# A change to a kernel

A Trainium2 kernel in raw Bass. Each change is traced through the code before it is run; then its result is given, and at the end why.

## The kernel

This version passes the check below. Parts that the changes do not touch are left out, as marked.

~~~python
from contextlib import ExitStack, contextmanager
import numpy as np
import concourse.bass as bass
from concourse import mybir
ALU = mybir.AluOpType
ACT = mybir.ActivationFunctionType
F32 = mybir.dt.float32
BF16 = mybir.dt.bfloat16
I32 = mybir.dt.int32
I16 = mybir.dt.int16
AX_X = mybir.AxisListType.X
P = 128
F = 128
TG = 4
# ... lines 15 to 17 left out
UNROLL = 4
PEEL = 8
# ... lines 20 to 22 left out
NGA = 8
SETTLE = 32
# ... lines 25 to 30 stand in the diff
    def behind(self, n):
        return Step(self.i, self.c - n, self.unroll)
    def at(self, lag):
        return self.i * self.unroll + (self.c - lag)
    def use(self, slots, lag):
        return self.i * (self.unroll // slots) + (self.c - lag) // slots
    def slot(self, slots, lag):
        return (self.c - lag) % slots
    def live(self, lag, n, start=0):
        return not isinstance(self.i, int) or start <= self.c - lag < n
def run_steps(eng, n, tail, body, unroll=UNROLL, peel=PEEL):
    for c in range(peel):
        body(Step(0, c, unroll))
    with eng.Fori(0, (n - peel) // unroll) as i:
        for k in range(unroll):
# ... lines 46 to 59 stand in the diff
def apart(eng, s_gate):
    eng.sem_inc(s_gate, 1)
class Chain:
    def __init__(self, eng, sem):
        self.eng, self.sem, self.n = eng, sem, 0
    def __call__(self, instruction):
        instruction.then_inc(self.sem, 1)
        self.n += 1
        self.eng.wait_ge(self.sem, self.n)
class Graph:
    def __init__(self, nc, ctx, N, E):
        self.N, self.E = N, E
        self.NBLK = -(-N // P)
        self.NBX = self.NBLK + 1
        self.NG = -(-(-(-E // GE)) // (2 * UNROLL)) * (2 * UNROLL)
# ... lines 75 to 83 left out
        fits = UNITS * (self.NG - UNIT_LAG) - self.NBX
        self.NA = fits // (UNITS + 2) // UNROLL * UNROLL
        self.NTA = self.NA * TG
        self.NMAIN = self.NA * GE // UNIT
# ... lines 88 to 93 stand in the diff
        assert self.NBX <= self.NFIX <= P and self.NMAIN <= 512 and self.NA >= 16
        self.acc_dram = [nc.dram_tensor(f"acc_dram{j}", [self.NACC, F], F32).ap() for j in range(TG)]
        self.split_dram = nc.dram_tensor("split_dram", [self.NBX * P, 3 * F], BF16).ap()
# ... lines 97 to 101 left out
        def sb(name, shape, dt=F32):
            return ctx.enter_context(nc.sbuf_tensor(name, shape, dt))
        self.s_got = [nc.alloc_semaphore(f"c_got{k}") for k in range(NGA)]
        self.gate = nc.alloc_semaphore("gate")
        NBX, NT, NG = self.NBX, self.NT, self.NG
        self.xs = sb("xs", [P, NBX, F])
        self.rstd = sb("rstd", [P, NBX])
        self.shift = sb("shift", [P, NBX])
# ... lines 110 to 116 left out
        self.base = sb("base", [P, NG], I32)
# ... lines 118 to 122 left out
        self.nid_res = sb("nid_res", [P, NG])
# ... lines 124 to 132 left out
        self.ones3 = sb("ones3", [P, P], BF16)
# ... lines 134 to 146 left out
        def sb(name, shape, dt=F32):
            return ctx.enter_context(nc.sbuf_tensor(name, shape, dt))
# ... lines 149 to 172 left out
def if_own(eng, g, own_program, other_program):
    own = eng.value_load(g.ctl[0:1, 0:1], min_val=0, max_val=1)
    with eng.If(own):
        own_program()
    with eng.Else():
        other_program()
# ... lines 179 to 198 left out
def add_window(nc, dve, g, sums, window, s_pass, s_sum, entry, number, start=0):
# ... lines 200 to 202 left out
    for mask, at in ((g.mask_hi, b), (g.mask_lo, b + 1)):
        to = sums[:, bass.ds(at, 1), :].rearrange("p a r -> p (a r)")
        nc.vector.scalar_tensor_tensor(to, window, mask[:, bass.ds(entry, 1)], to, ALU.mult, ALU.add).then_inc(s_sum, 1)
def norm_stats(nc, chain, g, bn, tmp, at):
# ... lines 207 to 211 left out
    chain(nc.vector.scalar_tensor_tensor(g.rstd[:, at], g.rstd[:, at], 1.0 / F, tmp[:, at], ALU.mult, ALU.add))
    chain(nc.vector.tensor_tensor(g.shift[:, at], mean_e, mean_o, ALU.add))
def norm_scale(nc, chain, g, at):
    chain(nc.vector.reciprocal(g.rstd[:, at], g.rstd[:, at]))
# ... lines 216 to 223 stand in the diff
    LAG = 2
    PART = NCH // 3
    WIDE = (QP - 1) // 32 * 32
    PIECES = 3 if WIDE else 2
    bounds = [0, PART * CB, 2 * PART * CB, NBX]
    NTA, NMAIN, NFIX = g.NTA, g.NMAIN, g.NFIX
    DIG = 16
    LOW = 8
    SLAB = P
    slabs = [(c, min(SLAB, NTA - c)) for c in range(0, NTA, SLAB)]
    BIG = float(1 << 20)
    with ExitStack() as ctx:
        def sb(name, shape, dt=F32):
            return ctx.enter_context(nc.sbuf_tensor(name, shape, dt))
        def sem(name):
            return nc.alloc_semaphore(name)
# ... lines 240 to 246 left out
        span_b = sb("span_b", [P, 2, NG])
        first_i = sb("first_i", [P, NG], I32)
        first = first_i[:, :].bitcast(F32)
# ... lines 250 to 256 stand in the diff
        part_i = sb("part_i", [P, 1], I32)
        iota_i = sb("iota_i", [P, R], I32)
        pow2_i = sb("pow2_i", [P, 1], I32)
# ... lines 260 to 272 left out
        before = sb("before", [P, P])
# ... lines 274 to 277 left out
        end = sb("end", [P, 1])
# ... lines 279 to 306 left out
        s_iota = sem("p_iota")
# ... lines 308 to 316 left out
        s_norm = sem("p_norm")
# ... lines 318 to 323 left out
        s_split_out = [sem(f"p_split_out{k}") for k in range(NSP)]
# ... lines 325 to 329 left out
        def _(sp):
# ... lines 331 to 339 left out
            def store(c):
                k = c % NSP
                sp.wait_ge(s_part3, c + 1)
                sp.dma_start(g.split_dram[c * CB * P:(c + 1) * CB * P, :].rearrange("(b p) f -> p b f", p=P),
                             split[k][:, :, :, :].rearrange("p b k f -> p b (k f)")).then_inc(s_split_out[k], 16)
# ... lines 345 to 354 left out
            sp.dma_start(span_b[:, :, :], g.span_dram.partition_broadcast(P)).then_inc(s_span_in, 16)
# ... lines 356 to 366 stand in the diff
            pool.wait_ge(s_iota, 1)
            nc.gpsimd.affine_select(out=g.ident[:, :], in_=g.ident[:, :], compare_op=ALU.not_equal, fill=1.0,
                                    base=0, pattern=[[-1, P]], channel_multiplier=1).then_inc(s_iota, 1)
            nc.gpsimd.iota(part_i[:, :], [[0, 1]], base=0, channel_multiplier=1).then_inc(s_iota, 1)
            nc.gpsimd.iota(iota_i[:, :], [[1, R]], base=0, channel_multiplier=0).then_inc(s_iota, 1)
# ... lines 372 to 377 stand in the diff
            for k in range(2):
# ... lines 379 to 386 left out
        def _(act):
            for k in range(3):
                to = min(bounds[k + 1], NBLK - 1)
                act.dma_start(g.xs[:, bounds[k]:to, :], x_main[:, bounds[k]:to, :]).then_inc(s_x[k], 16)
            act.wait_ge(s_pads, 1)
            act.dma_start(g.xs[0:x_rest, NBLK - 1, :], x[(NBLK - 1) * P:N, :]).then_inc(s_x[2], 16)
# ... lines 393 to 396 left out
            for k in range(2):
# ... lines 398 to 400 left out
                act.dma_start(g.biasb[k][:, :], bias[k].partition_broadcast(P)).then_inc(s_weights, 16)
            def columns(turn):
                col = (g.dstcol, g.srccol, g.etcol)[turn]
                for s in range(4):
                    act.wait_ge(s_col_tr, turn * 4 + s + 1)
                    nc.scalar.activation(col[:, :].rearrange("p (q s j) -> p s j q", s=4, j=TG)[:, s],
                                         g.bank[s][:, 0:TG * QP].rearrange("p (j q) -> p j q", j=TG), ACT.Copy).then_inc(s_col, 1)
            def deviation(k):
                rstd = g.rstd[:, bounds[k]:bounds[k + 1]]
                act.wait_ge(s_norm, 2 * k + 1)
                nc.scalar.activation(rstd, rstd, ACT.Sqrt, bias=g.eps[:, 0:1]).then_inc(s_std, 1)
            def second_part(c):
                act.wait_ge(s_rest1, c + 1)
                nc.scalar.activation(split[c % NSP][:, :, 1, :], rest[c % NR][:, :, :], ACT.Copy).then_inc(s_part2, 1)
            def split_chunk(c):
                need(act, s_rest1, c - NH + 1)
                for i in range(c * CB, c * CB + CB):
                    nc.scalar.activation(h[c % NH][:, i - c * CB, :], g.xs[:, i, :], ACT.Relu,
                                         bias=g.shift[:, i:i + 1], scale=g.rstd[:, i:i + 1]).then_inc(s_h, 1)
                act.wait_ge(s_h, c * CB + CB)
                need(act, s_split_out[c % NSP], c // NSP * 16)
                nc.scalar.activation(split[c % NSP][:, :, 0, :], h[c % NH][:, :, :], ACT.Copy).then_inc(s_part1, 1)
                if c >= LAG:
                    second_part(c - LAG)
# ... lines 425 to 443 stand in the diff
                    need(pe, s_col, k * 4 + s - 3)
# ... lines 445 to 461 left out
            pe.wait_ge(s_binned, len(slabs) + 1)
# ... lines 463 to 465 left out
            pe.wait_ge(s_binned, len(slabs) + 2)
            nc.tensor.matmul(g.bank[6][:, 0:P], hist_b, before[:, :], start=True, stop=True)
            nc.tensor.matmul(ends, upto[:, :], hist[:, :], start=True, stop=True).then_inc(s_counted, 1)
            pe.wait_ge(s_binned, len(slabs) + 3)
            nc.tensor.matmul(g.bank[7][:, 0:NMAIN], g.ones3[:, :], ended, start=True, stop=True).then_inc(s_counted, 1)
        @block.vector
        def _(dve):
            chain = Chain(dve, s_chain)
            v = nc.vector
            v.memset(g.xs[:, NBLK - 1:NBX, :], 0.0).then_inc(s_pads, 1)
# ... lines 476 to 481 left out
            def to_floats(k):
                if k == 0:
                    dve.wait_ge(s_parts, 1)
                dve.wait_ge(s_ids[k], 16 * PIECES)
                if k == 1:
                    v.tensor_copy(g.src16[0:QP, 0:EQ].bitcast(I16), ids[k]).then_inc(s_parts, 1)
                    dve.wait_ge(s_parts, 2)
                v.tensor_copy(idf[k], ids[k]).then_inc(s_idf, 1)
            def group_spans():
                by_group = [ap.rearrange("q (s e) -> q s e", s=4) for ap in (idf[0], idt.bitcast(F32))]
                dve.wait_ge(s_idf, 1)
                v.tensor_reduce(span[:, 0, :], by_group[0], AX_X, ALU.min).then_inc(s_span, 1)
                chain(v.scalar_tensor_tensor(by_group[1], by_group[0], float(PAD_DST), by_group[0], ALU.is_lt, ALU.mult))
                v.tensor_reduce(span[:, 1, :], by_group[1], AX_X, ALU.max).then_inc(s_span, 1)
# ... lines 496 to 501 left out
            def moments(k):
                dve.wait_ge(s_x[k], 32 if k == 2 else 16)
                for b in range(bounds[k], bounds[k + 1]):
                    v.bn_stats(bn[:, b, :], g.xs[:, b, :]).then_inc(s_bn, 1)
            def variance(k):
                dve.wait_ge(s_bn, bounds[k + 1])
                norm_stats(nc, chain, g, bn, bn_tmp, slice(bounds[k], bounds[k + 1]))
                v.engine_nop().then_inc(s_norm, 1)
            def scales(k):
                dve.wait_ge(s_std, k + 1)
                norm_scale(nc, chain, g, slice(bounds[k], bounds[k + 1]))
                v.engine_nop().then_inc(s_norm, 1)
            def third_part(c):
                dve.wait_ge(s_part2, c + 1)
                v.tensor_tensor(split[c % NSP][:, :, 2, :], rest[c % NR][:, :, :], split[c % NSP][:, :, 1, :],
                                ALU.subtract).then_inc(s_part3, 1)
            def split_chunks(c0, c1):
                for c in range(c0, c1):
                    need(dve, s_part3, c - NR + 1)
                    dve.wait_ge(s_part1, c + 1)
                    v.tensor_tensor(rest[c % NR][:, :, :], h[c % NH][:, :, :], split[c % NSP][:, :, 0, :],
                                    ALU.subtract).then_inc(s_rest1, 1)
# ... lines 524 to 530 stand in the diff
                chain(v.tensor_copy(first, first_i[:, :]))
                chain(v.tensor_scalar(g.trash_row[:, :], g.part[:, :], float(g.TRASH + 1), None, ALU.add))
# ... lines 533 to 548 left out
            def bin_masks():
                chain(v.tensor_scalar(hist_b.bitcast(I32), bin_i[:, :], 3, None, ALU.arith_shift_right))
                chain(v.tensor_copy(bin_hi[:, :], hist_b.bitcast(I32)))
                chain(v.tensor_scalar(hist_b.bitcast(I32), bin_i[:, :], LOW - 1, None, ALU.bitwise_and))
                chain(v.tensor_copy(bin_lo[:, :], hist_b.bitcast(I32)))
                chain(v.tensor_scalar(agree[:, :], bin_hi[:, 0:DIG // 2 * LOW], part_f[:, 0:1], None, ALU.is_equal))
                chain(v.tensor_scalar(agree_hi[:, :], bin_hi[:, :], part_f[:, 1:2], None, ALU.is_equal))
            def bin_picks():
                for b in range(LOW):
                    chain(v.scalar_tensor_tensor(pick[:, b * P:(b + 1) * P], bin_lo[:, :], float(b), agree_hi[:, :], ALU.is_equal, ALU.mult))
                v.engine_nop().then_inc(s_binned, 1)
# ... lines 560 to 578 left out
            def count_slabs(n0, n1):
                for n in range(n0, min(n1, len(slabs))):
                    c0, count = slabs[n]
                    need(dve, s_counted, n - 1)
                    for to, size, digit in ((one_hi[n % 2], DIG, digits[0]), (one_lo[n % 2], LOW, digits[1])):
                        ins = v.tensor_tensor(to[:, 0:count * size].rearrange("p (c d) -> p c d", d=size),
                                              g.iota_c[:, 0:size, 0].unsqueeze(1).to_broadcast([P, count, size]),
                                              digit[:, c0:c0 + count].unsqueeze(2).to_broadcast([P, count, size]), ALU.is_equal)
                    ins.then_inc(s_binned, 1)
            def bin_sums():
                dve.wait_ge(s_counted, len(slabs))
                chain(v.tensor_tensor(by_bin[:, :], g.bank[5][:, 0:DIG // 2 * LOW], agree[:, :], ALU.mult))
                chain(v.tensor_reduce(sums8[:, :], by_bin[:, :].rearrange("p (i b) -> p b i", b=LOW), AX_X, ALU.add))
            def histogram():
                dve.wait_ge(s_counted, len(slabs) + 1)
                chain(v.tensor_copy(hist[:, :], g.bank[5][:, 64:65]))
                v.tensor_copy(hist_b, hist[:, :].to_broadcast([P, P])).then_inc(s_binned, 1)
            def unit_ends():
                dve.wait_ge(s_counted, len(slabs) + 2)
                chain(v.tensor_copy(end[:, :], g.bank[5][:, 65:66]))
                v.tensor_scalar(ended, so.unit_row[:, 0:NMAIN], end[:, 0:1], None, ALU.is_ge).then_inc(s_binned, 1)
# ... lines 600 to 614 left out
            def main_units():
                dve.wait_ge(s_counted, len(slabs) + 3)
                chain(v.tensor_copy(so.unit_blk[:, 0:NMAIN], g.bank[7][:, 0:NMAIN]))
                chain(v.tensor_scalar(so.unit_off[:, 0:NMAIN], g.bank[7][:, 0:NMAIN], -float(P), None, ALU.mult))
            def duplicates():
                chain(v.tensor_scalar(pow2_i[:, :], g.part[:, :], -float(1 << 23), 190.0 * (1 << 23), ALU.mult, ALU.add))
                chain(v.tensor_copy(g.pow2[:, :].bitcast(I32), pow2_i[:, :]))
                chain(v.tensor_scalar(g.dup_above[:, :], pow2_i[:, :].bitcast(F32), 2.5, None, ALU.mult))
                v.memset(g.cnt[:, :, :], 0.0)
                v.memset(g.zero16[:, :], 0.0)
                v.memset(g.ones3[:, :], 1.0)
                chain(v.memset(g.bias3[:, :], 0.0))
                chain(v.memset(g.coef[0:2, :], 1.0))
                chain(v.memset(g.coef[0:1, :], float(P)))
# ... lines 629 to 636 stand in the diff
            def group_blocks():
                chain(v.tensor_scalar(g.blk[:, :], g.base[:, :], 7, None, ALU.arith_shift_right))
                chain(v.tensor_scalar(off_i[:, :], g.base[:, :], P - 1, None, ALU.bitwise_and))
                chain(v.tensor_copy(blk_f[:, :], g.blk[:, :]))
# ... lines 641 to 649 stand in the diff
                chain(v.tensor_scalar(blk_f[:, :], blk_f[:, :], float(P), g.part[:, 0:1], ALU.mult, ALU.add))
                chain(v.scalar_tensor_tensor(g.nid_res[:, :], g.mask_lo[:, :], float(P), blk_f[:, :], ALU.mult, ALU.add))
                chain(v.tensor_copy(g.ctl[:, :], fits[:, :]))
# ... lines 653 to 685 left out
            split_chunks(6, 8)
            count_slabs(0, 2)
            split_chunks(8, 9)
# ... lines 689 to 735 stand in the diff
    NTO = 4
    NU = 4
    HALF = TG // 2
    with ExitStack() as ctx:
        def sb(name, shape, dt=F32):
            return ctx.enter_context(nc.sbuf_tensor(name, shape, dt))
        def sem(name):
            return nc.alloc_semaphore(name)
        edges = [sb(f"edges{k}", [P, TG, F]) for k in range(NE)]
        rows = [sb(f"rows{k}", [2, GE], BF16) for k in range(NE)]
# ... lines 746 to 751 stand in the diff
        log1p = [sb(f"log1p{k}", [F, GE]) for k in range(2)]
# ... lines 753 to 765 left out
        idx = [sb(f"idx{k}", [P, TG], I32) for k in range(NTO)]
        bank_t, bank_e, bank_h = g.bank[0], g.bank[2], (g.bank[4], g.bank[5])
        bank_z, bank_r = (g.bank[1], g.bank[3]), g.bank[3]
        bank_c, bank_s = g.bank[5:7], g.bank[7]
# ... lines 770 to 775 stand in the diff
        s_unit = [sem(f"f_unit{k}") for k in range(NU)]
# ... lines 777 to 807 left out
        def _(sp):
# ... lines 809 to 826 left out
            def load_window(s):
                k = s.slot(NE, 2)
                need(sp, s_pass, s.at(NE + 1))
                first = sp.value_load(g.base[0:1, bass.ds(s.at(2), 1)], min_val=0, max_val=g.NROWS)
                sp.dma_start(win[k][:, :], g.split_dram[bass.ds(first, P), :]).then_inc(s_win[k], 16)
# ... lines 832 to 837 stand in the diff
                        load_edges(s, s.slot(NE, 0))
                        load_low(s, s.slot(NE, 0))
                    if s.live(2, NA):
                        load_window(s)
# ... lines 842 to 849 stand in the diff
                    if s.live(0, NG, start):
# ... lines 851 to 862 left out
                    if s.live(2, NG, start):
                        if windows.own:
                            load_window(s)
                        else:
                            k = s.slot(NE, 2)
                            with windows.passes(sp) as w:
                                sp.wait_ge(s_hot, windows.number(s.at(2), w) + 1)
                                first = sp.value_load(g.base[0:1, bass.ds(windows.entry(s.at(2), w), 1)], min_val=0, max_val=g.NROWS)
                                sp.dma_start(win[k][:, :], g.split_dram[bass.ds(first, P), :]).then_inc(s_win[k], 16)
# ... lines 872 to 881 left out
                run_span(sp, start, NG - UNROLL, UNROLL + 4, step, peel)
            def own_program():
# ... lines 884 to 889 stand in the diff
                adding(Windows(g, False), 0, PEEL)
            if_own(sp, g, own_program, other_program)
        @block.tensor
        def _(pe):
# ... lines 894 to 913 left out
            def spread(s, windows, two_banks):
# ... lines 915 to 919 left out
                with windows.passes(pe) as w:
                    q = windows.number(s.at(2), w)
                    pe.wait_ge(s_hot, q + 1)
                    pe.wait_ge(s_win[s.slot(NE, 2)], windows.number(s.use(NE, 2), w) * 16 + 16)
# ... lines 924 to 957 left out
            def adding(windows, start, peel):
# ... lines 959 to 992 left out
            def own_program():
# ... lines 994 to 997 left out
        def _(act):
            def edges_turned(s):
                need(act, s_tr, s.at(0) + 1)
                need(act, s_z, s.at(1))
                nc.scalar.activation(edges_t[s.slot(2, 0)][:, :], bank_t[:, :], ACT.Copy).then_inc(s_trc, 1)
            def magnitude(s, two_banks):
# ... lines 1004 to 1006 left out
                nc.scalar.activation(t[:, :], bank_z[s.slot(2, 1) if two_banks else 0][:, :], ACT.Abs, bias=g.b1c[:, 0:1]).then_inc(s_abs, 1)
            def exponent(s):
                t = log1p[s.slot(2, 1)]
                need(act, s_abs, s.at(1) + 1)
                nc.scalar.activation(t[:, :], t[:, :], ACT.Exp, scale=-1.0).then_inc(s_exp, 1)
            def logarithm(s):
                t = log1p[s.slot(2, 1)]
                need(act, s_exp, s.at(1) + 1)
                nc.scalar.activation(t[:, :], t[:, :], ACT.Ln, bias=1.0).then_inc(s_ln, 1)
            def copy_factor(s):
# ... lines 1017 to 1022 stand in the diff
                        edges_turned(s)
                    if s.live(1, NA):
                        magnitude(s, True)
                        exponent(s)
                        logarithm(s)
                    if s.live(2, NA):
                        need(act, s_sc[s.slot(NTO, 2)], s.use(NTO, 2) * (16 * TG))
# ... lines 1030 to 1036 stand in the diff
                    if s.live(0, NG, start):
                        edges_turned(s)
# ... lines 1039 to 1054 left out
                run_span(act, start, NG, 4, step, peel)
            def own_program():
# ... lines 1057 to 1063 stand in the diff
            for k in range(2):
                v.tensor_copy(msg[k][:, :, F:F + 1], g.pow2[:, 0:1].unsqueeze(1).to_broadcast([P, TG, 1]))
# ... lines 1066 to 1085 left out
                v.scalar_tensor_tensor(soft[k][:, :], bank_z[k if two_banks else 0][:, :], g.neg_b1[:, 0:1],
                                       log1p[k][:, :], ALU.max, ALU.add).then_inc(s_soft, 1)
# ... lines 1088 to 1093 stand in the diff
                        need(dve, s_h, s.at(2))
                        need(dve, s_ec, s.at(3) + 1)
# ... lines 1096 to 1101 left out
                    if s.live(2, NA):
                        need(dve, s_rank, s.at(2) + 1)
                        v.tensor_tensor(chosen[:, :, :], one_hot[s.slot(2, 2)][:, :, :],
                                        ranks.unsqueeze(2).to_broadcast([P, NBX, TG]), ALU.mult).then_inc(s_sel, 1)
# ... lines 1106 to 1114 left out
                    if s.live(2, NA):
                        need(dve, s_sel, s.at(2) * 2 + 1)
                        v.tensor_reduce(place[:, :], chosen[:, :, :].rearrange("p c j -> p j c"), AX_X, ALU.add).then_inc(s_sel, 1)
                        need(dve, s_totc, s.at(2) + 1)
# ... lines 1119 to 1125 stand in the diff
                    need(dve, s_red, b.at(lag) + 1)
                at = dve.value_load(so.unit_blk[0:1, bass.ds(b.at(lag) * UNITS + m, 1)], min_val=0, max_val=NBX - 1)
                to = g.xs[:, bass.ds(at, 1), :].rearrange("p a f -> p (a f)")
                need(dve, s_added, b.at(lag) * UNITS + m)
                v.tensor_tensor(to, to, reduced[m], ALU.add).then_inc(s_added, 1)
            def adding(windows, start, peel):
                def step(s):
# ... lines 1133 to 1161 left out
                    if s.live(4, NG, start):
# ... lines 1163 to 1165 left out
                        v.tensor_scalar(dup[:, :].unsqueeze(2), total[k][:, :, F:F + 1], g.dup_above[:, 0:1],
                                        g.trash_row[:, 0:1], ALU.is_gt, ALU.mult).then_inc(s_dup, 1)
# ... lines 1168 to 1181 left out
                    if s.live(2, NG, start) and not windows.own:
# ... lines 1183 to 1185 left out
                        with windows.passes(dve) as w:
# ... lines 1187 to 1189 left out
                            v.tensor_scalar(local[:, :], g.dstcol[:, four], g.base_f[:, bass.ds(w, 1)], None,
                                            ALU.subtract).then_inc(s_local, 1)
# ... lines 1192 to 1208 left out
                    dve.wait_ge(s_added, g.NU)
# ... lines 1210 to 1216 stand in the diff
                def step(s):
                    k = s.slot(NTO, 0)
                    need(pool, s_msg, s.at(0) + 1)
                    apart(pool, g.gate)
                    need(pool, s_idx, s.at(0) + 1)
                    for j in range(TG):
                        apart(pool, g.gate)
                        pool.indirect_dma_start(g.msg_dram[:, :], bass.IndirectOffsetOnAxis(ap=idx[k][:, j:j + 1], axis=0),
                                                total[k][:, j, :], None).then_inc(s_sc[k], 16)
                run_span(pool, 0, NA, 0, step)
            def adding(start):
                pool.wait_ge(so.s_cleared, 16 * TG * g.NCLEAR)
                def step(s):
                    k = s.slot(NTO, 0)
                    need(pool, s_idx, s.at(0) + 1)
                    for j in range(TG):
                        need(pool, s_sc[j], s.at(0) * 16)
                        apart(pool, g.gate)
                        pool.indirect_dma_start(g.acc_dram[j][:, :], bass.IndirectOffsetOnAxis(ap=idx[k][:, j:j + 1], axis=0),
                                                total[k][:, j, 0:F], None, compute_op=ALU.add).then_inc(s_sc[j], 16)
                run_span(pool, start, NG, 0, step)
            def own_program():
# ... lines 1239 to 1243 left out
def make_table(nc, g, hacc):
# ... lines 1245 to 1247 left out
    with ExitStack() as ctx:
        def sb(name, shape, dt=F32):
            return ctx.enter_context(nc.sbuf_tensor(f"{name}_0", shape, dt))
        def sem(name):
            return nc.alloc_semaphore(f"{name}_0")
# ... lines 1253 to 1267 left out
        rstd = [sb(f"trstd{k}", [P, 1]) for k in range(2)]
        shift = [sb(f"tshift{k}", [P, 1]) for k in range(2)]
# ... lines 1270 to 1284 left out
        def blocks(eng, body, last=ML):
# ... lines 1286 to 1292 left out
        def _(act):
            def step(s):
                if s.live(HL, NBLK):
# ... lines 1296 to 1298 left out
                    nc.scalar.activation(h[k][:, :], one(g.xs, s.at(HL)), ACT.Relu, bias=shift[k][:, 0:1],
                                         scale=rstd[k][:, 0:1]).then_inc(s_h, 1)
                if s.live(1, NBLK):
                    need(act, s_var, s.at(1) + 1)
                    nc.scalar.activation(rstd[s.slot(2, 1)][:, :], norm[s.slot(2, 1)][:, 1:2], ACT.Sqrt,
                                         bias=g.eps[:, 0:1]).then_inc(s_std, 1)
# ... lines 1305 to 1371 left out
            def step(s):
                if s.live(0, NBLK):
                    need(pool, s_added, s.at(3))
                    for j in range(TG // 2, TG):
                        pool.dma_start(sums[s.slot(4, 0)][:, j, :], g.acc_dram[j][bass.ds(s.at(0) * P, P), :]).then_inc(s_sums2[s.slot(4, 0)], 16)
# ... lines 1377 to 1380 left out
            def step(s):
                if s.live(0, NBLK):
                    need(sp, s_added, s.at(3))
                    for j in range(TG // 2):
                        sp.dma_start(sums[s.slot(4, 0)][:, j, :], g.acc_dram[j][bass.ds(s.at(0) * P, P), :]).then_inc(s_sums[s.slot(4, 0)], 16)
                if s.live(SL, NBLK):
                    k = s.slot(NST, SL)
                    need(sp, s_right, s.at(SL) + 1)
                    sp.dma_start(table[bass.ds(s.at(SL), 1)].rearrange("a p c -> (a p) c"), made[k][:, :]).then_inc(s_out[k], 16)
# ... lines 1390 to 1392 left out
def convolve(nc, g, hacc, which, out):
    NG = g.NG
# ... lines 1395 to 1403 left out
    with ExitStack() as ctx:
        def sb(name, shape, dt=F32):
            return ctx.enter_context(nc.sbuf_tensor(f"{name}_{which}", shape, dt))
        def sem(name):
            return nc.alloc_semaphore(f"{name}_{which}")
# ... lines 1409 to 1483 left out
                    def step(now):
                        if now.live(0, NG):
                            load_low(now)
                        if block_step(now, OUT0):
                            store_table(now.use(4, OUT0), now.slot(8, OUT0) // 4, None)
# ... lines 1489 to 1527 left out
            def step(s):
                k = s.slot(NGA, 0)
                need(pool, s_idx, s.at(0) + 1)
                for j in range(TG):
                    apart(pool, g.gate)
                    pool.indirect_dma_start(got[k][:, j, :], None, g.table_dram[which][:, :],
                                            bass.IndirectOffsetOnAxis(ap=idx[k][:, j:j + 1], axis=0)).then_inc(s_got[k], 16)
            run_steps(pool, NG, 0, step, LONG, HEAD)
        @block.tensor
        def _(pe):
# ... lines 1538 to 1583 left out
            def finish():
                def body(t, k, used):
                    turn(t)
                    multiply(t)
# ... lines 1588 to 1593 left out
        def _(act):
# ... lines 1595 to 1605 left out
            def program(windows, settled=False):
                share_lag = 2 if windows.own else 3
                def step(now):
# ... lines 1609 to 1612 left out
                    if s.live(share_lag, NG):
# ... lines 1614 to 1618 left out
                        with windows.passes(act) as w:
                            act.wait_ge(s_node, windows.number(s.at(share_lag), w) + 1)
                            for j in range(TG):
                                ins = nc.scalar.activation(share[k][:, j, :], to_node[k][:, :, j], ACT.Copy,
                                                           scale=g.etcol[:, bass.ds(s.at(share_lag) * TG + j, 1)])
# ... lines 1624 to 1632 left out
            def finish():
# ... lines 1634 to 1638 left out
                def body(t, k, used):
                    rectify(t)
                    copy_turned(t)
                    copy_right(t, k, used)
# ... lines 1643 to 1765 left out
~~~

## The check

Each version is built for the chip and then run in the instruction-level simulator with its race detector on. The run must end, and the outputs must be finite and agree with the reference within bounds. A version can fail by a data race, a semaphore race, a deadlock, NaN or inf, wrong values, a read of memory that it has not written, or a refusal by the build. The simulator fills memory that was never written with NaN and refuses most reads of bytes that still belong to an earlier tile. The race detector takes semaphore waits and drains, with what follows from them, as order. Queue order serves between TensorE's matmuls and transposes, except in the row-tile case below; on another engine it does not order a compute instruction's write after an earlier compute instruction's read, whatever the distance. It also counts as data races, when nothing orders them, two engines on one PSUM bank and 32-partition quadrant, reads included; two matmuls from different row tiles of one tiling mode into one bank and quadrant; and two Pool instructions in which different Q7 cores both read or both write the same 16 partitions, the cores being counted from each operand's start partition. A wait on an engine's compute instruction covers its earlier compute instructions. Most reads of SBUF or PSUM bytes last written under another tensor's name are refused, padding included.

## Change 1, to the kernel above

~~~diff
--- before.py
+++ after.py
@@ -25,6 +25,8 @@
 UNIT = 2 * P
 UNITS = 4
 UNIT_LAG = 10
+CB = 3
+CHUNK_STEPS = 8
 class Step:
     def __init__(self, i, c, unroll=UNROLL):
         self.i, self.c, self.unroll = i, c, unroll
@@ -46,14 +48,16 @@
             body(Step(i, peel + k, unroll))
     for c in range(n, n + tail):
         body(Step(0, c, unroll))
-def run_span(eng, start, end, tail, body, peel=PEEL):
+def run_span(eng, start, end, tail, body, peel=PEEL, unroll=UNROLL):
     for c in range(start, start + peel):
-        body(Step(0, c))
-    with eng.Fori(0, (end - start - peel) // UNROLL) as i:
-        for k in range(UNROLL):
-            body(Step(i, start + peel + k))
+        body(Step(0, c, unroll))
+    turns = (end - start - peel) // unroll
+    if turns:
+        with eng.Fori(0, turns) as i:
+            for k in range(unroll):
+                body(Step(i, start + peel + k, unroll))
     for c in range(end, end + tail):
-        body(Step(0, c))
+        body(Step(0, c, unroll))
 def need(eng, sem, value):
     if not isinstance(value, int) or value > 0:
         eng.wait_ge(sem, value)
@@ -88,6 +92,11 @@
         self.CLEAR = -(-(self.NBLK + 2) // (self.NA // TG)) * P
         self.NCLEAR = -(-(self.NROWS + 2 * P) // self.CLEAR)
         self.NACC = self.NCLEAR * self.CLEAR
+        self.NCH = self.NBX // CB
+        self.NEARLY = max(self.NCH // 3, self.NCH - TG * self.NCLEAR // CHUNK_STEPS)
+        self.NLATE = self.NCH - self.NEARLY
+        self.NLS = self.NLATE * CHUNK_STEPS
+        assert 2 * CHUNK_STEPS <= self.NLS <= TG * self.NCLEAR
         self.NSET = self.NG - self.NA - UNIT_LAG
         self.NU = UNITS * self.NSET
         self.NFIX = self.NU - self.NMAIN
@@ -216,8 +225,7 @@
     chain(nc.vector.scalar_tensor_tensor(g.shift[:, at], g.shift[:, at], -0.5, g.rstd[:, at], ALU.mult, ALU.mult))
 def prepare(nc, g, so, x, src, dst, edge_type, W1, b1, W2, b2, basis, comp, root, bias):
     N, E, NG, NBLK, NBX, QP, EQ = g.N, g.E, g.NG, g.NBLK, g.NBX, g.QP, g.EQ
-    CB = 3
-    NCH = NBX // CB
+    NCH, NEARLY = g.NCH, g.NEARLY
     NSP = 4
     NH = 4
     NR = 3
@@ -250,7 +258,8 @@
         off_f = sb("off_f", [P, NG])
         blk_f = sb("blk_f", [P, NG])
         off_i = sb("off_i", [P, NG], I32)
-        widest = sb("widest", [P, 1])
+        widest = sb("widest", [P, 2])
+        ready_i = g.nid_res[:, :].bitcast(I32)
         fits = sb("fits", [P, 2])
         done_i = sb("done_i", [P, NG], I32)
         done_f = done_i[:, :].bitcast(F32)
@@ -356,11 +365,11 @@
             for c in range(PART):
                 store(c)
             store_rows()
-            for c in range(PART, NCH):
+            for c in range(PART, NEARLY):
                 store(c)
             sp.wait_ge(s_rows, 12 * 16)
             for k in range(NSP):
-                sp.wait_ge(s_split_out[k], 16 * len(range(k, NCH, NSP)))
+                sp.wait_ge(s_split_out[k], 16 * len(range(k, NEARLY, NSP)))
         @block.gpsimd
         def _(pool):
             nc.gpsimd.memset(g.ident[:, :], 0.0).then_inc(s_iota, 1)
@@ -372,6 +381,8 @@
             nc.gpsimd.iota(first_i[:, :], [[P, NG]], base=0, channel_multiplier=0).then_inc(s_iota, 1)
             nc.gpsimd.iota(done_i[:, :], [[1, NG // 4], [0, 4]], base=1 - SETTLE // 4, channel_multiplier=0).then_inc(s_iota, 1)
             nc.gpsimd.iota(bin_i[:, :], [[1, P]], base=0, channel_multiplier=0).then_inc(s_iota, 1)
+            nc.gpsimd.iota(ready_i, [[CB * P, NG // CHUNK_STEPS], [0, CHUNK_STEPS]], base=(CB * NEARLY - 1) * P - 1,
+                           channel_multiplier=0).then_inc(s_iota, 1)
             nc.gpsimd.iota(so.unit_row[:, 0:NMAIN], [[UNIT, NMAIN]], base=0, channel_multiplier=0).then_inc(s_iota, 1)
             pool.wait_ge(s_weights, 16 * 12)
             chain = Chain(pool, s_wrel)
@@ -425,19 +436,20 @@
             columns(0)
             deviation(0)
             columns(1)
-            for k in range(3):
-                act.wait_ge(s_norm, 2 * k + 2)
-                for c in range(bounds[k] // CB, bounds[k + 1] // CB):
-                    split_chunk(c)
-                    if c == 2 * PART + 3:
-                        columns(2)
-                    if k < 2 and c == bounds[k + 1] // CB - 3:
-                        deviation(k + 1)
-            for c in range(NCH - LAG, NCH):
+            act.wait_ge(s_norm, 2)
+            for c in range(NEARLY):
+                if c == PART:
+                    act.wait_ge(s_norm, 4)
+                split_chunk(c)
+                if c == PART - 3:
+                    deviation(1)
+            for c in range(NEARLY - LAG, NEARLY):
                 second_part(c)
+            columns(2)
+            deviation(2)
         @block.tensor
         def _(pe):
-            pe.wait_ge(s_iota, 8)
+            pe.wait_ge(s_iota, 9)
             def turn_ids(k):
                 pe.wait_ge(s_idf, k + 1)
                 for s in range(4):
@@ -524,7 +536,7 @@
                     if c >= LAG:
                         third_part(c - LAG)
             def constants():
-                dve.wait_ge(s_iota, 8)
+                dve.wait_ge(s_iota, 9)
                 chain(v.tensor_copy(g.part[:, :], part_i[:, :]))
                 chain(v.tensor_copy(g.iota_c[:, :, :], bin_i[:, :].unsqueeze(2).to_broadcast([P, P, TG])))
                 chain(v.tensor_copy(g.iota_r[:, :], iota_i[:, :]))
@@ -629,8 +641,12 @@
             def group_bases():
                 dve.wait_ge(s_span_in, 16)
                 chain(v.tensor_tensor(off_f[:, :], span_b[:, 1, :], span_b[:, 0, :], ALU.subtract))
-                chain(v.reduce_max(widest[:, :], off_f[:, :], AX_X))
-                chain(v.tensor_scalar(fits[:, 0:1], widest[:, :], float(P), None, ALU.is_lt))
+                chain(v.reduce_max(widest[:, 0:1], off_f[:, :], AX_X))
+                chain(v.tensor_copy(off_f[:, :], ready_i))
+                chain(v.tensor_tensor(off_f[:, :], span_b[:, 0, :], off_f[:, :], ALU.subtract))
+                chain(v.reduce_max(widest[:, 1:2], off_f[:, :], AX_X))
+                chain(v.tensor_scalar(fits[:, 0:1], widest[:, 0:1], float(P), None, ALU.is_lt))
+                chain(v.tensor_scalar(fits[:, 0:1], widest[:, 1:2], 0.0, fits[:, 0:1], ALU.is_le, ALU.mult))
                 chain(v.tensor_tensor(g.base_f[:, :], span_b[:, 0, :], first, ALU.subtract))
                 chain(v.scalar_tensor_tensor(g.base_f[:, :], g.base_f[:, :], fits[:, 0:1], first, ALU.mult, ALU.add))
                 chain(v.tensor_copy(g.base[:, :], g.base_f[:, :]))
@@ -641,9 +657,9 @@
                 chain(v.tensor_copy(off_f[:, :], off_i[:, :]))
                 chain(v.tensor_copy(done_f, done_i[:, :]))
                 chain(v.tensor_tensor(done_f, done_f, blk_f[:, :], ALU.subtract))
-                chain(v.reduce_max(widest[:, :], done_f, AX_X))
+                chain(v.reduce_max(widest[:, 0:1], done_f, AX_X))
             def group_masks():
-                chain(v.tensor_scalar(fits[:, 1:2], widest[:, :], 0.0, fits[:, 0:1], ALU.is_le, ALU.mult))
+                chain(v.tensor_scalar(fits[:, 1:2], widest[:, 0:1], 0.0, fits[:, 0:1], ALU.is_le, ALU.mult))
                 chain(v.tensor_scalar(g.mask_hi[:, :], off_f[:, :], g.part[:, 0:1], None, ALU.is_le))
                 chain(v.tensor_scalar(g.mask_lo[:, :], g.mask_hi[:, :], -1.0, 1.0, ALU.mult, ALU.add))
                 chain(v.tensor_scalar(g.neg_nid[:, :], g.base_f[:, :], g.part[:, 0:1], -1.0, ALU.add, ALU.mult))
@@ -689,47 +705,30 @@
             bin_constants()
             split_chunks(9, PART)
             scales(1)
-            split_chunks(PART, PART + 1)
+            split_chunks(PART, NEARLY)
             count_slabs(2, 4)
-            split_chunks(PART + 1, PART + 2)
+            for c in range(NEARLY - LAG, NEARLY):
+                third_part(c)
+            bin_masks()
+            count_slabs(4, 6)
+            to_floats(2)
+            count_slabs(6, len(slabs))
             moments(2)
-            split_chunks(PART + 2, PART + 3)
+            bin_sums()
+            bin_picks()
             variance(2)
-            bin_masks()
-            split_chunks(PART + 3, PART + 4)
-            count_slabs(4, 6)
-            split_chunks(PART + 4, PART + 5)
-            count_slabs(6, len(slabs))
-            split_chunks(PART + 5, PART + 6)
-            to_floats(2)
-            bin_sums()
-            split_chunks(PART + 6, PART + 7)
-            bin_picks()
-            split_chunks(PART + 7, PART + 8)
-            duplicates()
-            split_chunks(PART + 8, PART + 9)
             group_bases()
-            split_chunks(PART + 9, 2 * PART)
             scales(2)
-            split_chunks(2 * PART, 2 * PART + 1)
             histogram()
-            split_chunks(2 * PART + 1, 2 * PART + 2)
             group_blocks()
             unit_ends()
-            split_chunks(2 * PART + 2, 2 * PART + 4)
+            duplicates()
             group_masks()
-            split_chunks(2 * PART + 4, 2 * PART + 5)
             fix_units()
-            split_chunks(2 * PART + 5, 2 * PART + 6)
             wanted()
             main_units()
-            split_chunks(2 * PART + 6, 2 * PART + 7)
             same_partition()
-            split_chunks(2 * PART + 7, 2 * PART + 9)
             biases()
-            split_chunks(2 * PART + 9, NCH)
-            for c in range(NCH - LAG, NCH):
-                third_part(c)
 def filter_layer(nc, g, so, edge_attr, src):
     N, E, NG, NA, NBX = g.N, g.E, g.NG, g.NA, g.NBX
     NE = 4
@@ -746,6 +745,10 @@
         low = [sb(f"low{k}", [P, 2, GE], BF16) for k in range(NE)]
         unit = [sb(f"unit{k}", [P, UNITS, UNIT // P, F + 1]) for k in range(NU)]
         unit_hot = [sb(f"unit_hot{k}", [P, UNITS, UNIT // P, P]) for k in range(2)]
+        pieces = [unit[k][:, :, :, :].rearrange("p m k f -> p (m k f)") for k in range(3)]
+        chunk_h = pieces[0][:, 0:CB * F].rearrange("p (b f) -> p b f", f=F)
+        chunk_rest = pieces[1][:, 0:CB * F].rearrange("p (b f) -> p b f", f=F)
+        chunk_split = pieces[2].bitcast(BF16)[:, 0:CB * 3 * F].rearrange("p (b k f) -> p b k f", k=3, f=F)
         place = sb("place", [P, TG])
         win = [sb(f"win{k}", [P, 3 * F], BF16) for k in range(NE)]
         edges_t = [sb(f"edges_t{k}", [F, GE]) for k in range(2)]
@@ -770,6 +773,9 @@
         counts = bank_s[:, 0:R]
         reduced = [bank_r[:, m * P:(m + 1) * P] for m in range(UNITS)]
         ranks = g.bank[6][:, 0:NBX]
+        s_chunk_act = sem("f_chunk_act")
+        s_chunk_dve = sem("f_chunk_dve")
+        s_chunk_out = sem("f_chunk_out")
         s_one = sem("f_one")
         s_rank = sem("f_rank")
         s_sel = sem("f_sel")
@@ -832,6 +838,11 @@
             def clear(chunk, j):
                 sp.dma_start(g.acc_dram[j][bass.ds(chunk * g.CLEAR, g.CLEAR), :].rearrange("(p r) f -> p (r f)", p=P),
                              so.zeros[:, :]).then_inc(so.s_cleared, 16)
+            def store_chunk(m):
+                sp.wait_ge(s_chunk_dve, m * 2 + 2)
+                apart(sp, g.gate)
+                sp.dma_start(g.split_dram[bass.ds((m + g.NEARLY) * (CB * P), CB * P), :].rearrange("(b p) f -> p b f", p=P),
+                             chunk_split.rearrange("p b k f -> p b (k f)")).then_inc(s_chunk_out, 16)
             def plain():
                 def step(s):
                     if s.live(0, NA):
@@ -842,8 +853,18 @@
                 def clearing_step(s):
                     step(s)
                     clear(s.use(TG, 0), s.slot(TG, 0))
-                run_span(sp, 0, TG * g.NCLEAR, 0, clearing_step)
-                run_span(sp, TG * g.NCLEAR, NA, 2, step, 2 * UNROLL)
+                def chunk_step(s):
+                    m = s.use(CHUNK_STEPS, 0)
+                    if s.slot(CHUNK_STEPS, 0) == 2:
+                        need(sp, s_chunk_out, m * 16)
+                        apart(sp, g.gate)
+                    clearing_step(s)
+                    if s.slot(CHUNK_STEPS, 0) == 6:
+                        store_chunk(m)
+                run_span(sp, 0, g.NLS, 0, chunk_step, CHUNK_STEPS, CHUNK_STEPS)
+                sp.wait_ge(s_chunk_out, g.NLATE * 16)
+                run_span(sp, g.NLS, TG * g.NCLEAR, 0, clearing_step, 0)
+                run_span(sp, TG * g.NCLEAR, NA, 2, step, min(2 * UNROLL, NA - TG * g.NCLEAR))
             def adding(windows, start, peel):
                 def step(s):
                     b = s.behind(start)
@@ -884,6 +905,10 @@
                 plain()
                 adding(Windows(g, True), NA, 16)
             def other_program():
+                with sp.Fori(0, g.NLATE) as m:
+                    store_chunk(m)
+                    sp.wait_ge(s_chunk_out, m * 16 + 16)
+                    apart(sp, g.gate)
                 with sp.Fori(0, g.NCLEAR) as i:
                     for j in range(TG):
                         clear(i, j)
@@ -1017,6 +1042,21 @@
                 need(act, s_e, s.at(2) + 1)
                 need(act, s_msg, s.at(3))
                 nc.scalar.activation(factor[s.slot(2, 2)][:, :], bank_e[:, :], ACT.Copy).then_inc(s_ec, 1)
+            def chunk_first(m):
+                for b in range(CB):
+                    at = (m + g.NEARLY) * CB + b
+                    if b == 0:
+                        need(act, s_chunk_dve, m * 2)
+                        apart(act, g.gate)
+                    nc.scalar.activation(chunk_h[:, b, :], g.xs[:, bass.ds(at, 1), :].rearrange("p a f -> p (a f)"), ACT.Relu,
+                                         bias=g.shift[:, bass.ds(at, 1)], scale=g.rstd[:, bass.ds(at, 1)]).then_inc(s_chunk_act, 1)
+                need(act, s_chunk_out, m * 16)
+                apart(act, g.gate)
+                act.wait_ge(s_chunk_act, m * (CB + 2) + CB)
+                nc.scalar.activation(chunk_split[:, :, 0, :], chunk_h[:, :, :], ACT.Copy).then_inc(s_chunk_act, 1)
+            def chunk_second(m):
+                act.wait_ge(s_chunk_dve, m * 2 + 1)
+                nc.scalar.activation(chunk_split[:, :, 1, :], chunk_rest[:, :, :], ACT.Copy).then_inc(s_chunk_act, 1)
             def plain():
                 def step(s):
                     if s.live(0, NA):
@@ -1030,7 +1070,14 @@
                         nc.scalar.activation(total[s.slot(NTO, 2)][:, :, F:F + 1],
                                              g.srccol[:, bass.ds(s.at(2) * TG, TG)].unsqueeze(2), ACT.Copy).then_inc(s_totc, 1)
                         copy_factor(s)
-                run_span(act, 0, NA, 4, step)
+                def chunk_step(s):
+                    step(s)
+                    if s.slot(CHUNK_STEPS, 0) == 0:
+                        chunk_first(s.use(CHUNK_STEPS, 0))
+                    if s.slot(CHUNK_STEPS, 0) == 2:
+                        chunk_second(s.use(CHUNK_STEPS, 0))
+                run_span(act, 0, g.NLS, 0, chunk_step, CHUNK_STEPS, CHUNK_STEPS)
+                run_span(act, g.NLS, NA, 4, step, 0)
             def adding(windows, start, peel):
                 def step(s):
                     b = s.behind(start)
@@ -1057,7 +1104,12 @@
                 plain()
                 adding(Windows(g, True), NA, 16)
             nc.scalar.preload_act_table_set("natural_log_exp_and_others")
-            if_own(act, g, own_program, lambda: adding(Windows(g, False), 0, PEEL))
+            def other_program():
+                with act.Fori(0, g.NLATE) as m:
+                    chunk_first(m)
+                    chunk_second(m)
+                adding(Windows(g, False), 0, PEEL)
+            if_own(act, g, own_program, other_program)
         @block.vector
         def _(dve):
             v = nc.vector
@@ -1088,6 +1140,15 @@
             def message(s, to, lag, bank):
                 v.tensor_tensor(to[:, :, 0:F], bank[:, :].rearrange("p (j f) -> p j f", j=TG),
                                 factor[s.slot(2, lag)][:, :].rearrange("p (j f) -> p j f", j=TG), ALU.mult).then_inc(s_msg, 1)
+            def chunk_remainder(m):
+                need(dve, s_chunk_dve, m * 2)
+                apart(dve, g.gate)
+                dve.wait_ge(s_chunk_act, m * (CB + 2) + CB + 1)
+                v.tensor_tensor(chunk_rest[:, :, :], chunk_h[:, :, :], chunk_split[:, :, 0, :], ALU.subtract).then_inc(s_chunk_dve, 1)
+            def chunk_third(m):
+                dve.wait_ge(s_chunk_act, m * (CB + 2) + CB + 2)
+                v.tensor_tensor(chunk_split[:, :, 2, :], chunk_rest[:, :, :], chunk_split[:, :, 1, :],
+                                ALU.subtract).then_inc(s_chunk_dve, 1)
             def plain():
                 def step(s):
                     if s.live(3, NA):
@@ -1119,7 +1180,14 @@
                         need(dve, s_sel, s.at(2) * 2 + 2)
                         v.tensor_tensor(idx[s.slot(NTO, 2)][:, :], place[:, :], so.within[:, bass.ds(s.at(2) * TG, TG)],
                                         ALU.add).then_inc(s_idx, 1)
-                run_span(dve, 0, NA, 4, step)
+                def chunk_step(s):
+                    step(s)
+                    if s.slot(CHUNK_STEPS, 0) == 1:
+                        chunk_remainder(s.use(CHUNK_STEPS, 0))
+                    if s.slot(CHUNK_STEPS, 0) == 3:
+                        chunk_third(s.use(CHUNK_STEPS, 0))
+                run_span(dve, 0, g.NLS, 0, chunk_step, CHUNK_STEPS, CHUNK_STEPS)
+                run_span(dve, g.NLS, NA, 4, step, 0)
             def add_unit(b, m):
                 lag = UNIT_LAG + 3
                 if m == 0:
@@ -1210,7 +1278,12 @@
             def own_program():
                 plain()
                 adding(Windows(g, True), NA, 16)
-            if_own(dve, g, own_program, lambda: adding(Windows(g, False), 0, PEEL))
+            def other_program():
+                with dve.Fori(0, g.NLATE) as m:
+                    chunk_remainder(m)
+                    chunk_third(m)
+                adding(Windows(g, False), 0, PEEL)
+            if_own(dve, g, own_program, other_program)
         @block.gpsimd
         def _(pool):
             def plain():
~~~

### Trace

1. Hunks in order.
 - `CB`, `CHUNK_STEPS`: module constants 3 and 8.
 - `run_span`: adds `unroll`, and skips a loop of zero turns.
 - `Graph`: `NCH`, `NEARLY`, `NLATE`, `NLS` and an assert.
 - `prepare`: takes `NEARLY`; `widest` becomes [P, 2]; `ready_i` is an int view of `g.nid_res`.
 - sp: stores and final waits stop at `NEARLY`.
 - pool: one more iota, into `ready_i`.
 - act: split loop to `NEARLY`, then `columns(2)`, `deviation(2)`.
 - PE and DVE: `s_iota` wait 8 becomes 9.
 - `group_bases`, `group_blocks`, `group_masks`: second test on `widest[:, 1:2]`; old uses take column 0.
 - DVE order: late chunks removed; `to_floats(2)`, `moments(2)`, `variance(2)`, `bin_sums`, `duplicates` and others moved.
 - `filter_layer`: `chunk_h`, `chunk_rest`, `chunk_split` as views of `unit[0..2]`; semaphores `s_chunk_act`, `s_chunk_dve`, `s_chunk_out`.
 - filter sp, act, dve: chunk pipeline in both own and other programs.

2. `run_span` and sizes. N and E are not printed, so a trial set serves: NBX 126, NA 184, CLEAR 384, NCLEAR 43. NCH is 42, `TG * NCLEAR // 8` is 21, so NEARLY = max(14, 21) = 21, NLATE 21, NLS 168, and 16 <= 168 <= 172. The sp spans run 0..168 (peel 8, 20 turns of 8), 168..172 (1 turn of 4), 172..184 (peel 8, 1 turn). `use(TG, 0)` with unroll 8 is `i*2 + c//4`, so clears go on one chunk per four steps. act and dve run 0..168, then 4 turns of 4 from 168 with a tail of 4. The step numbering has no gap.

3. `s_iota`. The old increments are memset, affine_select, part_i, iota_i, first_i, done_i, bin_i and unit_row, which makes 8. The new one makes 9 and both waits say 9. `ready_i` is read in `group_bases` after `constants` has waited for 9, and `nid_res` is rewritten only in `group_masks`, later on the same chained engine. The bytes keep the name `nid_res`. This closes.

4. The readiness test. Is a window loaded before its rows are stored? Group q is loaded at step q+2. At step 8k+2 sp first does `need(sp, s_chunk_out, m * 16)` with m = k, so chunks up to NEARLY+k-1 have landed. `ready` for q = 8k is `(3*(NEARLY+k) - 1)*128 - 1`; a minimum at or below it puts the last row `min + 127` at most at `384*(NEARLY+k) - 2`, inside the stored rows. Groups 8k+6 and 8k+7 load at steps 8k+8 and 8k+9, with the same k. After step 168, `sp.wait_ge(s_chunk_out, g.NLATE * 16)` covers the rest. How padded groups get their minimum is in left-out lines. No fault shows here.

5. The chunk pipeline. Per chunk act increments 3 Relu + 1 + 1 = 5, which matches `m * (CB + 2)`. For m = 0: act reaches 3, then writes part 0 (4); dve waits 4 and writes rest (dve 1); act waits 1 and writes part 1 (5); dve waits 5 and writes part 2 (dve 2); sp waits 2 and stores (16). For m = 1: `chunk_h` is rewritten after dve 2, `chunk_split` after out 16, `chunk_rest` after dve 2, whose own wait on 5 covers the read by `chunk_second`. For m = 20 the waits are 40, 320, 103 and so on, in the same pattern. Each wait names a fixed full count with one DMA in flight.

6. Sizes of the views. `unit[k]` holds 4*2*129 = 1032 fp32 per partition; `chunk_h` uses 384, and `chunk_split` uses 1152 of 2064 bf16. They fit. The first use of `unit` for units by the adding phase is in left-out lines.

7. act and DVE in `prepare`. `s_norm` goes 1 (variance 0), 2 (scales 0), 3, 4, 5, 6. act waits 4 at c = PART, after `deviation(1)` has waited 3 at PART - 3. DVE runs `scales(1)` before `split_chunks(PART, NEARLY)`. `third_part` for the last two chunks waits on `second_part`, which act issues straight after its loop. `deviation(2)` waits 5, which `variance(2)` gives with no need of act beyond what is done. No cycle among the printed lines. `to_floats(2)` merely comes earlier; any aliasing of `idf[2]` is in left-out lines.

8. The moved DVE calls against PE's waits. `s_binned` gets one increment per slab, then `bin_picks` gives len+1, `histogram` len+2, `unit_ends` len+3. PE's tail is:
 `pe.wait_ge(s_binned, len(slabs) + 3)`
 `nc.tensor.matmul(g.bank[7][:, 0:NMAIN], g.ones3[:, :], ended, ...)`.
 Who writes `g.ones3`? The printed writer is `v.memset(g.ones3[:, :], 1.0)` inside `duplicates()`.
 Old order: `bin_picks`, `duplicates`, `group_bases`, `histogram`, `group_blocks`, `unit_ends`. The memset came ahead of the increment to len+3, and the wait covered it.
 New order: `histogram`, `group_blocks`, `unit_ends`, `duplicates`. The increment to len+3 sits on the `ended` instruction, before the memset.

9. Does another wait hold the matmul back? Between that wait and the matmul there is no line. PE's earlier waits are for `s_binned` len+1 and len+2, both before the memset. DVE needs PE only in `main_units`, through `s_counted` len+3, which comes after `duplicates` and orders neither side before the other. So the stationary operand is unordered with its memset.

10. Which comes first in time? After `ended`, DVE must run three chained instructions on `pow2_i`, `g.pow2` and `g.dup_above`, each waiting on its own completion, then memset `g.cnt` and `g.zero16`, and only then `ones3`. PE needs just one semaphore to load its weights. The read happens while `ones3` has never been written, unless a left-out line also fills it; as a `g` tensor it is allocated before `prepare`. The same pair is also a data race, since the memset lands after an unordered read. The bytes there hold the NaN fill.

11. The other outputs of `duplicates`. `bias3` serves `biases()`, which is called later; `coef`, `pow2` and `cnt` have no printed PE reader before the block ends. `ended` itself and `hist_b` are still ordered by their increments. Only `ones3` lost its cover.

12. Weighing. The chunk pipeline and the readiness bound hold as printed. The fault is the move of `duplicates()` behind `unit_ends()`: PE is released at len+3 and reads `g.ones3` before its memset. It is met in `prepare`, ahead of anything in the filter layer, and by timing the unwritten read precedes the memset with which it races. The forecast is a read of never-written memory, with a data-race report as the nearest alternative.

Verdict before the run: it reads memory that it has not written, or goes out of bounds (chance of passing: 6 in 100).

### Result

The version read memory that it had not written, or went out of bounds.

~~~text
RuntimeError: Attempt to read data for sbuf tensor ones3 (id: 31) accessed memory that's uninitialized
~~~

## Trying a fix

Step 8 found this fault. The message's `ones3` is the stationary operand of the bank 7 matmul, freed by `s_binned` at `len(slabs) + 3` before the memset in `duplicates()`. That call must precede `unit_ends()`; its former place, before `group_bases()`, restores the cover.

~~~diff
--- before.py
+++ after.py
@@ -718,4 +718,5 @@
             bin_picks()
             variance(2)
+            duplicates()
             group_bases()
             scales(2)
@@ -723,5 +724,4 @@
             group_blocks()
             unit_ends()
-            duplicates()
             group_masks()
             fix_units()
~~~

The `ones3` memset now comes earlier on DVE than the `ended` instruction, whose completion takes `s_binned` to `len(slabs) + 3`, so PE's wait covers it. Counts and space are unchanged, and `duplicates()` again lies between `bin_picks()` and `group_bases()`. The main risk is a second fault that the stop in `prepare` hid: the earlier `to_floats(2)`, or the reuse of `unit` buffers for late chunks, both resting partly on left-out lines. Chance of passing: 82 in 100.

The patched version passed the check.

The run confirms that the unwritten read of `ones3` is gone and that nothing hidden behind it fails this check; it was not run on a chip. The patch cures the fault: the wait for `len(slabs) + 3` again covers the memset. It adds no wait and keeps the late chunks. It gives up only the late place of `duplicates()`. The whole call placed directly before `unit_ends()`, or the `ones3` memset alone moved there, would also precede that increment; neither was tried.

## Why change 1 failed

The check's rule on unwritten memory decides the case, together with the rule that a wait on an engine's compute instruction covers its earlier compute instructions. Before the change, `duplicates()` ran ahead of `unit_ends()`, so PE's last wait also covered the memset. A chip is exposed too: the Trainium skill's architecture page says that engines run in parallel and that unsynced access to the same memory is a real hazard. Stale values could give wrong `so.unit_blk` entries.

The trace in hindsight. The forecast before the run was right. Step 8 decided it by comparing the old and new order of the DVE calls with the wait for `len(slabs) + 3`; step 10 gave the timing.

Step 9 is false in one clause, "DVE needs PE only in `main_units`": `count_slabs`, `bin_sums`, `histogram` and `unit_ends` also wait on `s_counted`. Only the printed wait for `len(slabs) + 3` is in `main_units`, so the conclusion stands.

The sizes in step 2 are a trial set. Steps 4, 6 and 7 left padded groups, the first use of `unit` and the aliasing of `idf[2]` to left-out lines. The patched version's pass shows no fault from them at the sizes and inputs checked, and proves no more. The race named in step 10 is on the same pair of accesses, and the patched version does not have it.

To carry over. When setup calls are reordered on one engine, check for each write in a moved call which increment another engine waits on before reading those bytes, and that the write still precedes that increment.
